# A change to a kernel

A Trainium2 kernel in raw Bass. Each change is traced through the code before it is run; then its result is given, and at the end why.

## The inputs

The reference program's inputs, by name, type and shape:

~~~text
L0_attn_x: float32 [1, 4096, 256]
L0_attn_ln1_g: float32 [256]
L0_attn_ln1_b: float32 [256]
L0_attn_Wqkv: float32 [256, 768]
L0_attn_bqkv: float32 [768]
L0_attn_Wo: float32 [256, 256]
L0_attn_bo: float32 [256]
L0_attn_ln2_g: float32 [256]
L0_attn_ln2_b: float32 [256]
L0_attn_W1: float32 [256, 1024]
L0_attn_b1: float32 [1024]
L0_attn_W2: float32 [1024, 256]
L0_attn_b2: float32 [256]
L0_ffn_rw: float32 [8, 256]
L0_ffn_rb: float32 [8]
L0_ffn_w1: float32 [8, 256, 1024]
L0_ffn_b1: float32 [8, 1024]
L0_ffn_w2: float32 [8, 1024, 256]
L0_ffn_b2: float32 [8, 256]
L0_ffn_sw1: float32 [256, 1024]
L0_ffn_sb1: float32 [1024]
L0_ffn_sw2: float32 [1024, 256]
L0_ffn_sb2: float32 [256]
~~~

## The kernel

This version passes the check below. Parts that the changes do not touch are left out, as marked.

~~~python
import numpy as np
import concourse.bass as bass
from concourse import mybir
from contextlib import ExitStack
F32, BF16, I32 = mybir.dt.float32, mybir.dt.bfloat16, mybir.dt.int32
F32R = mybir.dt.float32r
ACT, ALU, AX = mybir.ActivationFunctionType, mybir.AluOpType, mybir.AxisListType
P = 128
N, D = 4096, 256
H, HD = 16, 16
F, E = 1024, 8
NT = N // P
CH = 512
NC = N // CH
TPC = CH // P
EPS = 1e-5
def root_steps(nc, dve, made, out, var, root, t):
    sem, n = made
    steps = (lambda: nc.vector.reciprocal(out, root),
# ... lines 20 to 23 left out
    for step in steps:
# ... lines 25 to 28 left out
def product(nc, out, lhs, rhs, pick_l, pick_r, n, ready=None):
    terms = [(b, l, r) for b in range(n) for l, r in ((0, 0), (0, 1), (1, 0))]
    for at, (b, l, r) in enumerate(terms):
        if ready and (l, r) == (0, 0):
            ready(b)
        mm = nc.tensor.matmul(out, pick_l(lhs[l], b), pick_r(rhs[r], b), start=(at == 0), stop=(at == len(terms) - 1))
    return mm
def project_tokens(nc, io, scratch, keep):
    x, wqkv, rwT = io["x"], io["wqkv"], io["rwT"]
    with ExitStack() as ctx:
        sb = lambda name, shape, dt=F32: ctx.enter_context(nc.sbuf_tensor("proj_" + name, shape, dt))
        sem = lambda name: ctx.enter_context(nc.semaphore("proj_" + name))
        X = XN = keep["XN"]
        XNs = sb("XNs", [P, TPC, D])
        XNN = sb("XNN", [P, TPC, D])
        XT = sb("XT", [P, 2, CH])
# ... lines 45 to 47 left out
        RW = sb("RW", [P, 2, E])
# ... lines 49 to 55 left out
        QS = sb("QS", [P, 2, 2 * D])
        QR = sb("QR", [P, TPC, 2 * D])
# ... lines 58 to 68 left out
        WRAW = [flat(buf)[:, 0:3 * D] for buf in (QS, YS)]
# ... lines 70 to 85 left out
        ps = ctx.enter_context(nc.psum_tensor("psA", [P, 8, CH], F32))
        TB, QKB, VB, QTB = 0, 2, 4, 6
# ... lines 88 to 99 left out
        consts, first_part = sem("consts"), sem("first_part")
        x_in = [sem(f"x_in{c}") for c in range(NC // 2)]
        xv = x.rearrange("o (t p) d -> p (o t) d", p=P)
        with nc.Block() as block:
            @block.sync
            def _(sp):
                for c in range(NC):
                    sp.dma_start(X[:, TPC * c:TPC * (c + 1), :], xv[:, TPC * c:TPC * (c + 1), :]).then_inc(x_in[c // 2], 16)
                for dst, src in ((WRAW[0], wqkv[0:P, :]),
# ... lines 109 to 112 left out
                                 (BQ[:, :], io["bqkv"].rearrange("(a n) -> a n", a=1).broadcast_to([P, 3 * D])),
                                 (RB[:, :], io["rb"].rearrange("(a n) -> a n", a=1).broadcast_to([P, E])),
# ... lines 115 to 117 left out
                                 (SB2[:, :], io["sb2"].rearrange("(a n) -> a n", a=1).broadcast_to([P, D]))):
# ... lines 119 to 121 left out
                for buf, half in ((QB, 0), (QC, 1)):
                    sp.dma_start(buf[:, :, :].rearrange("p a b -> p (a b)").rearrange("p (f d) -> p f d", d=D),
                                 io["sw2"].rearrange("(h f p) d -> h p f d", p=P, h=2)[half, :, :, :]).then_inc(s2_in, 16)
                with sp.Fori(0, NC) as c:
# ... lines 126 to 138 left out
                sp.wait_ge(y_out, 16 * (NC + 1))
                for half in range(2):
                    sp.wait_ge(v_out[half], 16 * (NT // 2 + 1))
                for u in range(4):
                    sp.wait_ge(p_out[u], 16 * (NC + 1))
            @block.gpsimd
            def _(pool):
                nc.gpsimd.memset(ident[:, :], 0.0).then_inc(consts, 1)
                nc.gpsimd.memset(VA[:, :, :, :], 0.0).then_inc(consts, 1)
                pool.wait_ge(consts, 2)
                nc.gpsimd.affine_select(out=ident[:, :], in_=ident[:, :], compare_op=ALU.not_equal, fill=1.0,
                                        base=0, pattern=[[-1, P]], channel_multiplier=1).then_inc(va_ok, 1)
# ... lines 151 to 155 left out
                with pool.Fori(0, NC) as c:
                    for j in range(TPC):
                        pool.wait_ge(qk_biased, TPC * c + j + 1)
                        pool.wait_ge(rotated, TPC * c + j + 1)
                        nc.gpsimd.tensor_tensor(
                            QC[:, j % 2, :].rearrange("p (h d) -> p h d", d=HD),
                            QB[:, j % 2, :].rearrange("p (h d) -> p h d", d=HD),
                            COS[:, bass.ds(TPC * c + j, 1), :].broadcast_to([P, 2 * H, HD]), ALU.mult).then_inc(cosed, 1)
            @block.vector
            def _(dve):
# ... lines 166 to 172 left out
                for c in range(NC):
                    dve.wait_ge(x_in[c // 2], 32)
                    for t in range(TPC * c, TPC * (c + 1)):
                        nc.vector.bn_stats(ST[:, t, :], X[:, t, :]).then_inc(stats, 1)
# ... lines 177 to 183 left out
                for t in range(NT):
                    nc.vector.tensor_scalar(XN[:, t, :], X[:, t, :], MV[:, t, 0:1], R1[:, t:t + 1],
# ... lines 186 to 200 left out
                def rotate(c, j):
                    dve.wait_ge(cosed, TPC * c + j + 1)
                    dve.wait_ge(sined, 2 * (TPC * c + j + 1))
                    nc.vector.tensor_tensor(QR[:, j, :], QC[:, j % 2, :], QS[:, j % 2, :], ALU.add).then_inc(rotated, 1)
# ... lines 205 to 215 left out
                with dve.Fori(0, NC) as c:
                    for j in range(TPC):
# ... lines 218 to 232 left out
                        qs = QS[:, j % 2, :].rearrange("p (h d) -> p h d", d=HD)
                        for lo, hi in ((0, HD // 2), (HD // 2, 0)):
                            nc.vector.tensor_tensor(qs[:, :, lo:lo + HD // 2], qb[:, :, hi:hi + HD // 2],
                                                    SIN[:, bass.ds(TPC * c + j, 1), lo:lo + HD // 2].broadcast_to([P, 2 * H, HD // 2]),
# ... lines 237 to 255 left out
            def _(act):
# ... lines 257 to 286 left out
                with act.Fori(0, NC) as c:
                    stage_first((c + 1) % NC * TPC)
                    stage_second((c + 1) % NC * TPC)
# ... lines 290 to 300 left out
            def _(pe):
                def transposes(c, hidden):
                    for v, (src, need) in enumerate(((XNs, 1), (XNN, 5))):
                        pe.wait_ge(chunk_in, 5 * c + need)
                        for k in range(2):
                            if hidden is not None:
                                pe.wait_ge(h_act, hidden - 3 + 2 * v + k)
                            for j in range(TPC):
                                mm = nc.tensor.transpose(ps[:, TB + 2 * v + k, j * P:(j + 1) * P], src[:, j, k * P:(k + 1) * P], ident[:, :])
                            mm.then_inc(xposed, 1)
# ... lines 311 to 315 left out
                with pe.Fori(0, NC) as c:
                    pe.wait_ge(xt_ready, 4 * c + 4)
                    pe.wait_ge(nx_lo, 2 * (c + 1))
                    for j in range(TPC):
                        tok = slice(j * P, (j + 1) * P)
# ... lines 321 to 330 left out
                        for k in range(2):
                            mm = nc.tensor.matmul(ps[:, VB + j % 2, D:D + E], XT[:, k, tok], RW[:, k, :], start=(k == 0), stop=(k == 1))
                        mm.then_inc(v_ps, 1)
# ... lines 334 to 343 left out
                    for j in range(TPC):
                        pe.wait_ge(low_made, 4 * c + j + 1)
                        for i in range(TPC):
                            if j == 0:
                                pe.wait_ge(rotated, TPC * c + i + 3)
                            mm = nc.tensor.transpose(ps[:, QTB + j % 2, i * P:(i + 1) * P], QR[:, i, j * P:(j + 1) * P], ident[:, :])
                        mm.then_inc(qt_ps, 1)
# ... lines 351 to 357 left out
def routing(nc, ctx, scratch, keep, ps):
    CAP = N // E
    sb = lambda name, shape, dt=F32: ctx.enter_context(nc.sbuf_tensor("route_" + name, shape, dt))
    sem = lambda name: ctx.enter_context(nc.semaphore("route_" + name))
# ... lines 362 to 384 left out
    consts, cum, link, ohb, slots, sent = sem("r_consts"), sem("r_cum"), sem("r_link"), sem("r_ohb"), sem("r_slots"), sem("r_sent")
    zeroed, zeroed_row = sem("r_zeroed"), sem("r_zeroed_row")
    over_t = lambda ap: ap.rearrange("p (a e) -> p a e", a=1).broadcast_to([P, NT, E])
    over_e = lambda ap: ap.rearrange("p (t a) -> p t a", a=1).broadcast_to([P, NT, E])
# ... lines 389 to 392 left out
    def constants(pool):
        nc.gpsimd.memset(tri[:, :], 1.0).then_inc(consts, 1)
        nc.gpsimd.memset(ones[:, :], 1.0).then_inc(consts, 1)
        nc.gpsimd.memset(ZR[:, :], 0.0).then_inc(zeroed_row, 1)
        pool.wait_ge(consts, 2)
        nc.gpsimd.affine_select(out=tri[:, :], in_=tri[:, :], compare_op=ALU.is_gt, fill=0.0, base=0,
                                pattern=[[1, P]], channel_multiplier=-1).then_inc(consts, 1)
        nc.gpsimd.iota(TOKI[:, :], pattern=[[P, NT]], base=0, channel_multiplier=1).then_inc(consts, 1)
# ... lines 401 to 405 left out
                                         in_=keep["XN"][:, t, :], in_offset=None).then_inc(sent, 16)
        pool.wait_ge(sent, 16 * NT)
    def count(pe):
        for i in range(2):
            pe.wait_ge(ohb, i + 1)
            pe.wait_ge(consts, 4)
            rhs = OHB[:, i, :, :].rearrange("p t e -> p (t e)")
            nc.tensor.matmul(ps[:, 2 * i, 0:NT * E], tri[:, :], rhs, start=True, stop=True).then_inc(cum, 1)
            nc.tensor.matmul(ps[:, 2 * i + 1, 0:NT * E], ones[:, :], rhs, start=True, stop=True).then_inc(cum, 1)
    def choose(dve):
        v = nc.vector
        made = [0]
        def link_up(ins):
            made[0] += 1
            ins.then_inc(link, 1)
            dve.wait_ge(link, made[0])
        def first_of(logits, i):
            link_up(v.tensor_reduce(M[:, :], logits[:, :, :], AX.X, ALU.max))
            link_up(v.tensor_tensor(A[:, :, :], logits[:, :, :], over_e(M[:, :]), ALU.is_equal))
            link_up(v.tensor_tensor(A[:, :, :], A[:, :, :], over_t(W8[:, :]), ALU.mult))
            link_up(v.tensor_reduce(R[i][:, :], A[:, :, :], AX.X, ALU.max))
            link_up(v.tensor_tensor(OH[i][:, :, :], A[:, :, :], over_e(R[i][:, :]), ALU.is_equal))
        def places(i, out):
            psv = lambda b: ps[:, b, 0:NT * E].rearrange("p (t e) -> p t e", e=E)
            dve.wait_ge(cum, 2 * (i + 1))
            link_up(v.tensor_copy(B[:, :, :], psv(2 * i + 1)))
            for e in range(E):
                link_up(v.tensor_tensor_scan(INC[:, :, e], ONE[:, :], B[:, :, e], 0.0, ALU.mult, ALU.add))
            link_up(v.tensor_tensor(B[:, :, :], INC[:, :, :], B[:, :, :], ALU.subtract))
            link_up(v.tensor_tensor(POS[:, :, :], psv(2 * i), B[:, :, :], ALU.add))
        for e in range(E):
            link_up(v.memset(W8[:, e:e + 1], float(E - e)))
        link_up(v.memset(ONE[:, :], 1.0))
        first_of(LG, 0)
        v.tensor_copy(OHB[:, 0, :, :], OH[0][:, :, :]).then_inc(ohb, 1)
        link_up(v.scalar_tensor_tensor(B[:, :, :], OH[0][:, :, :], BIG, LG[:, :, :], ALU.mult, ALU.add))
        first_of(B, 1)
        places(0, POS)
        link_up(v.tensor_tensor(A[:, :, :], OH[0][:, :, :], POS[:, :, :], ALU.mult))
        link_up(v.tensor_reduce(PT1[:, :], A[:, :, :], AX.X, ALU.add))
        link_up(v.tensor_scalar(KEPT[:, :], PT1[:, :], float(CAP), None, ALU.is_lt))
        link_up(v.tensor_scalar(USED[:, :], INC[:, NT - 1, :], float(CAP), None, ALU.min))
        link_up(v.tensor_scalar(OVF[:, :], KEPT[:, :], -1.0, 1.0, ALU.mult, ALU.add))
        v.tensor_tensor(OHB[:, 1, :, :], OH[1][:, :, :], over_e(OVF[:, :]), ALU.mult).then_inc(ohb, 1)
        places(1, POS)
        link_up(v.tensor_tensor(A[:, :, :], POS[:, :, :], over_t(USED[:, :]), ALU.add))
        link_up(v.tensor_tensor(A[:, :, :], A[:, :, :], OH[1][:, :, :], ALU.mult))
        link_up(v.tensor_reduce(PT2[:, :], A[:, :, :], AX.X, ALU.add))
        link_up(v.tensor_scalar(T2[:, :], PT2[:, :], float(CAP), None, ALU.is_lt))
        link_up(v.tensor_tensor(T2[:, :], T2[:, :], OVF[:, :], ALU.mult))
        link_up(v.tensor_tensor(FB[:, :], OVF[:, :], T2[:, :], ALU.subtract))
        for r, pos, gate, out in ((R[0], PT1, KEPT, S1), (R[1], PT2, T2, S2)):
            link_up(v.tensor_scalar(out[:, :], r[:, :], -float(CAP), float(N), ALU.mult, ALU.add))
            link_up(v.tensor_tensor(out[:, :], out[:, :], pos[:, :], ALU.add))
            link_up(v.tensor_tensor(out[:, :], out[:, :], gate[:, :], ALU.mult))
        dve.wait_ge(consts, 4)
        link_up(v.tensor_copy(TOK[:, :], TOKI[:, :]))
        link_up(v.tensor_scalar(TOK[:, :], TOK[:, :], float(N), None, ALU.add))
        link_up(v.tensor_tensor(TOK[:, :], TOK[:, :], FB[:, :], ALU.mult))
        link_up(v.tensor_tensor(S1[:, :], S1[:, :], S2[:, :], ALU.add))
        link_up(v.tensor_tensor(S1[:, :], S1[:, :], TOK[:, :], ALU.add))
        link_up(v.tensor_copy(SLOT[:, :], S1[:, :]))
        link_up(v.tensor_scalar(S1[:, :], S1[:, :], float(N - 1), None, ALU.min))
        link_up(v.tensor_copy(TAKE[:, :], S1[:, :]))
        link_up(v.tensor_scalar(KEPT[:, :], FB[:, :], -1.0, 1.0, ALU.mult, ALU.add))
        dve.sem_inc(slots, 1)
    return zero_places, constants, send_rows, count, choose, zeroed_row, ZR
HG = 4
NG = H // HG
TILE = P // 2
MROW, MROWS = 32, 4
TERMS = ((0, 0, 0), (HD, 0, 1), (MROW + MROWS, 1, 0))
KROWS = HD * len(TERMS) + MROWS
BIG = -1e30
def key_blocks(c):
    full = [(kb, 0) for kb in range(TPC * c + 1)]
    short = [(TPC * c + r, r) for r in reversed(range(1, TPC))]
    order = []
    for at, unit in enumerate(full):
        order.append(unit)
# ... lines 486 to 496 stand in the diff
        upto.append([])
        for k, (_, r) in enumerate(units[i]):
            room = min(room, 1.0) + PACE * (TPC - r) / TPC
            while at < end(i + 1 + AHEAD) and room >= cost[at]:
                room -= cost[at]
                at += 1
            if k >= len(units[i]) - 3:
                at = max(at, end(i + 2))
            if (i, k) == (LS - 1, len(units[i]) - 1):
                at = end(LS + AHEAD)
            upto[i].append(at)
    return upto
def attend(nc, io, scratch, keep):
    qk = scratch["qkp"].rearrange("s (w g b t d) n -> s w g t d b n", w=2, g=NG, b=2, t=2)
    vv = scratch["v"].rearrange("(t p) (g n) -> g p t n", p=P, g=NG)
    ao = scratch["ao"].rearrange("(g h d) n -> g h d n", g=NG, h=HG)
    den = scratch["den"].rearrange("(g h) n -> g h n", g=NG)
# ... lines 514 to 520 stand in the diff
    s_base = [1 + sum(2 * len(u) + 1 for u in units[:i]) for i in range(LS + 1)]
    u_base = [sum(len(u) for u in units[:i]) for i in range(LS + 1)]
    j_base = [sum(len(j) for j in jobs[:i]) for i in range(LS + 1)]
    ahead = [(m, n) for m in range(LS + AHEAD) for n in range(len(jobs[m % LS]))]
    upto = max_pass_pace(steps, units, jobs, j_base)
    RING = 3
    rows_at = lambda i: len(units[i]) - 2
    s_of = lambda i, k, pair: s_base[i] + 2 * k + pair + (1 if k > rows_at(i) else 0)
    s_rows = lambda i: s_base[i] + 2 * (rows_at(i) + 1)
    with ExitStack() as ctx:
        sb = lambda name, shape, dt=F32: ctx.enter_context(nc.sbuf_tensor("attn_" + name, shape, dt))
        sem = lambda name: ctx.enter_context(nc.semaphore("attn_" + name))
# ... lines 533 to 547 stand in the diff
        kv_in = [[sem(f"kv{w}_in{c}") for c in range(NC)] for w in range(2)]
        rows_set, early, consts, masks, ones_made, ones_in, stepped = sem("rows_set"), sem("early"), sem("consts"), sem("masks"), sem("ones_made"), sem("ones_in"), sem("stepped")
        scored, expd, pv_done, ou_ready = sem("scored"), sem("expd"), sem("pv_done"), sem("ou_ready")
        maxed, reduced, negmax, mparts = sem("maxed"), sem("reduced"), sem("negmax"), sem("mparts")
        ou_out = [sem("ou_out0"), sem("ou_out1")]
        zero_places, constants, send_rows, count, choose, zero_row, ZR = routing(nc, ctx, scratch, keep, ps)
        zeros_row = ZR[0:MROWS, :].rearrange("p (a n) -> p a n", a=1).broadcast_to([MROWS, 2 * CH // D, D])
        with nc.Block() as block:
            @block.sync
            def _(sp):
                def load_q(group, i):
                    c = steps[i % LS][1]
                    for t in range(2):
                        for r, a, _ in TERMS:
                            sp.dma_start(QS[TILE * t + r:TILE * t + r + HD, i % 4, :, :].bitcast(F32),
                                         qk[a, 0, bass.ds(group, 1), t, :, :, c * CH:(c + 1) * CH].rearrange("g d b n -> (g d) b n")).then_inc(q_in[i % 4], 16)
                        sp.dma_start(QS[TILE * t + MROW:TILE * t + MROW + MROWS, i % 4, :, :].bitcast(F32).rearrange("p b (x n) -> p (b x) n", n=D),
                                     zeros_row).then_inc(q_in[i % 4], 16)
                def load_k(w, group, c):
                    for t in range(2):
                        for r, _, a in TERMS:
                            sp.dma_start(KS[w][TILE * t + r:TILE * t + r + HD, :, c * CH:(c + 1) * CH].bitcast(F32),
                                         qk[a, 1, bass.ds(group, 1), t, :, :, c * CH:(c + 1) * CH].rearrange("g d b n -> (g d) b n")).then_inc(kv_in[w][c], 16)
                def load_v(w, group, c):
                    sp.dma_start(V[w][:, TPC * c:TPC * (c + 1), :],
                                 vv[bass.ds(group, 1), :, TPC * c:TPC * (c + 1), :].rearrange("g p t n -> (g p) t n")).then_inc(kv_in[w][c], 16)
                def store_sums(first, i):
                    w, c = steps[i]
                    for h in range(HG):
                        sp.dma_start(ao[bass.ds(first + w, 1), h, :, c * CH:(c + 1) * CH].rearrange("g r n -> (g r) n"),
                                     OU[32 * h:32 * h + HD, i % 2, :]).then_inc(ou_out[i % 2], 16)
                        sp.dma_start(den[bass.ds(first + w, 1), h:h + 1, c * CH:(c + 1) * CH].rearrange("g r n -> (g r) n"),
                                     OU[32 * h + HD:32 * h + HD + 1, i % 2, :]).then_inc(ou_out[i % 2], 16)
                sp.wait_ge(ones_made, 4)
# ... lines 582 to 589 stand in the diff
                        load_q(0, c)
                    load_k(0, 0, c)
                    load_v(0, 0, c)
                zero_places(sp)
                sp.dma_start(keep["W1"][:, :, :], io["w1"][0, :, :].rearrange("(k p) f -> p k f", p=P)).then_inc(early, 16)
                sp.dma_start(keep["W2"][:, :, :], io["w2"][0, :, :].rearrange("(f p) d -> p f d", p=P)).then_inc(early, 16)
                with sp.Fori(0, NG // 2) as g:
                    here = sp.snap(g * 2)
                    after = sp.snap((g + 1) % (NG // 2) * 2)
                    for i in range(LS):
                        sp.wait_ge(scored, g * S_PER + s_base[i])
                        sp.sem_inc(stepped, 1)
                        load_q(here + steps[i + 1 + AHEAD][0] if i + 1 + AHEAD < LS else after, i + 1 + AHEAD)
                        if i == 0:
                            sp.wait_ge(pv_done, g * U_PER + RING)
                            sp.sem_inc(stepped, 1)
                            for c in range(NC):
                                load_k(1, here + 1, c)
                                load_v(1, here + 1, c)
                        if i == NC + 1:
                            sp.wait_ge(pv_done, g * U_PER + RING + u_base[NC])
                            sp.sem_inc(stepped, 1)
                            for c in range(NC):
                                load_k(0, after, c)
                                load_v(0, after, c)
                        if i > 0:
                            sp.wait_ge(ou_ready, g * LS + i + 1)
                            sp.sem_inc(stepped, 1)
                            store_sums(here, i - 1)
                    sp.wait_ge(ou_ready, g * LS + LS + 1)
                    sp.sem_inc(stepped, 1)
                    store_sums(here, LS - 1)
                sp.wait_ge(early, 32)
                for half in range(2):
                    sp.wait_ge(ou_out[half], 32 * HG * (NG * NC // 2 + 1))
                for s in range(4):
                    sp.wait_ge(q_in[s], 128 * (LS // 4 * (NG // 2) + (1 if s <= AHEAD else 0)))
                for c in range(NC):
                    for w in range(2):
                        sp.wait_ge(kv_in[w][c], 112 * (NG // 2 + 1 - w))
            @block.gpsimd
            def _(pool):
                for b in range(2):
                    nc.gpsimd.memset(ONES[:, b, :], float(b)).then_inc(ones_made, 1)
                pool.wait_ge(ones_made, 2)
                for b in range(2):
# ... lines 636 to 671 stand in the diff
                        pe.wait_ge(expd, used)
                    for t in range(2):
                        for j in range(TPC):
                            mm = nc.tensor.matmul(ps[TILE * t + MROW:TILE * t + MROW + MROWS, 2 * (s % 2), j * P:(j + 1) * P],
                                                  MH[:, i % 4, j, t, :, :].rearrange("p b s -> p (b s)"), idb[:, :], start=True, stop=True)
                    mm.then_inc(scored, 1)
                def scores(g, i, k, pair):
                    w, c = steps[i]
                    kb, r = units[i][k]
                    s = s_of(i, k, pair)
                    if s > 1:
                        pe.wait_ge(expd, g * S_PER + s - 1)
                    if k == 0 and pair == 0:
                        pe.wait_ge(rows_set, g * LS + i + 1)
                        pe.wait_ge(expd, g * S_PER + (s_rows(i - 1) if i > 0 else 0) + 1)
                    for t in range(2):
                        rows = slice(TILE * t, TILE * t + KROWS)
# ... lines 689 to 696 stand in the diff
                    kb, r = units[i][k]
                    pe.wait_ge(expd, g * S_PER + s_of(i, k, 1) + 1)
                    if k == 0:
                        pe.wait_ge(ou_ready, g * LS + i + 1)
                    u = u_base[i] + k
                    for h in range(HG):
                        mm = nc.tensor.matmul(ps[32 * h:32 * (h + 1), PV, r * P:CH], V[w][:, kb, 32 * h:32 * (h + 1)],
                                              PB[:, u % RING, h, r * P:CH], start=(k == 0), stop=(k == len(units[i]) - 1))
                    mm.then_inc(pv_done, 1)
# ... lines 706 to 716 stand in the diff
                    at = j_base[AHEAD]
                    for i in range(LS):
                        def ask(count):
# ... lines 720 to 726 stand in the diff
                            scores(g, i, k, 0)
                            ask(at + new // 4)
                            scores(g, i, k, 1)
                            ask(upto[i][k] - new // 2)
                            if k == rows_at(i):
                                max_rows(i + 1, s_rows(i), g * S_PER + s_rows(i) - 1, g * LS + i + 2)
                            if behind is not None:
                                weigh(g, *behind)
                            behind = (i, k)
                            ask(upto[i][k])
                    weigh(g, *behind)
            @block.scalar
            def _(act):
                def rows(i, s, need):
                    act.wait_ge(scored, need)
                    for t in range(2):
                        rows = slice(TILE * t + MROW, TILE * t + MROW + MROWS)
                        nc.scalar.activation(QS[rows, i % 4, :, :], ps[rows, 2 * (s % 2):2 * (s % 2) + 1, :].broadcast_to([MROWS, 2, CH]),
                                             ACT.Copy).then_inc((rows_set, expd)[t], 1)
                def sums(g, i):
                    act.wait_ge(pv_done, RING + g * U_PER + u_base[i + 1])
                    act.wait_ge(ou_out[i % 2], 32 * HG * (g * (LS // 2) + i // 2 + 1))
                    nc.scalar.activation(OU[:, i % 2, :], ps[:, PV, :], ACT.Copy).then_inc(ou_ready, 1)
                act.sem_inc(ou_out[0], 32 * HG)
                act.sem_inc(ou_out[1], 32 * HG)
                act.wait_ge(q_in[0], 128)
                rows(0, 0, 1)
                with act.Fori(0, NG // 2) as g:
                    for i in range(LS):
                        for k in range(len(units[i])):
                            kb, r = units[i][k]
                            u = u_base[i] + k
                            for pair in range(2):
                                s = s_of(i, k, pair)
                                act.wait_ge(scored, g * S_PER + s + 1)
                                if pair == 0:
                                    act.wait_ge(pv_done, g * U_PER + u + 1)
                                nc.scalar.activation(PB[:, u % RING, 2 * pair:2 * pair + 2, r * P:CH],
                                                     ps[:, 2 * (s % 2):2 * (s % 2) + 2, r * P:CH], ACT.Exp, scale=HD ** -0.5).then_inc(expd, 1)
                            if k == rows_at(i):
                                rows(i + 1, s_rows(i), g * S_PER + s_rows(i) + 1)
                            if k == 0 and i > 0:
                                sums(g, i - 1)
                    sums(g, LS - 1)
# ... lines 771 to 780 stand in the diff
                        dve.wait_ge(mparts, before)
                    slot = m % 4
                    nc.vector.tensor_reduce(NM[:, slot, :], MX[:, slot, :, 0:steps[m % LS][1] + 1], AX.X, ALU.max, negate=True).then_inc(negmax, 1)
                    dve.wait_ge(negmax, 2 * before + 1)
                    nm = NM[:, slot, :].rearrange("p (j b t) -> p j t b", b=2, t=2)
                    nc.vector.tensor_copy(MH[:, slot, :, :, :, 0], nm).then_inc(negmax, 1)
                    dve.wait_ge(negmax, 2 * before + 2)
                    nc.vector.tensor_tensor(MH[:, slot, :, :, :, 1], nm, MH[:, slot, :, :, :, 0], ALU.subtract).then_inc(mparts, 1)
                choose(dve)
                for m in range(AHEAD):
                    for n, job in enumerate(jobs[m], j_base[m]):
                        reduce_job(m, n, n + 1, job)
                    finish(m, j_base[m + 1], m)
                with dve.Fori(0, NG // 2) as g:
                    for m in range(AHEAD, LS + AHEAD):
                        first = j_base[m] if m < LS else J_PER + j_base[m - LS]
                        dve.wait_ge(negmax, 2 * (g * LS + m))
                        for off, job in enumerate(jobs[m % LS], first):
                            reduce_job(m, off, g * J_PER + off + 1, job)
                        finish(m, g * J_PER + first + len(jobs[m % LS]), g * LS + m)
def networks(nc, io, scratch, keep, kind):
    experts, dense = kind == "experts", kind == "dense"
    FBK = F // P
    KX = D // P
    QW = 4
    with ExitStack() as ctx:
        sb = lambda name, shape, dt=F32: ctx.enter_context(nc.sbuf_tensor(f"{name}_{kind}", shape, dt))
        sem = lambda name: ctx.enter_context(nc.semaphore(f"{kind}_{name}"))
        EB = E if experts else 1
        XI = sb("XI", [P, TPC, D])
        XF = sb("XF", [P, KX, CH])
        XH, XL = sb("XH", [P, KX, CH], F32R), sb("XL", [P, KX, CH], F32R)
        W1, W2, W1H, W1L, W2H, W2L = [keep[name] for name in ("W1", "W2", "W1H", "W1L", "W2H", "W2L")]
        B1 = sb("B1", [P, EB, FBK])
        B2 = sb("B2", [P, EB, D])
        HT = sb("HT", [P, FBK, CH])
        HH, HL = sb("HH", [P, FBK, CH], F32R), sb("HL", [P, FBK, CH], F32R)
        Y = sb("Y", [P, TPC, D])
        X1, MV, ident = keep["XN"], keep["MV"], keep["ident"]
        ps = ctx.enter_context(nc.psum_tensor(f"ps_{kind}", [P, 8, CH], F32))
        TB, YB, OB = 0, 4, (6, 7, 2, 3)
        b_in, x_in, w2_hi, w2_lo = sem("b_in"), sem("x_in"), sem("w2_hi"), sem("w2_lo")
        xposed, x_sb, x_hi, x_lo = sem("xposed"), sem("x_sb"), sem("x_hi"), sem("x_lo")
        h_ps, h_act, h_hi, h_lo = sem("h_ps"), sem("h_act"), sem("h_hi"), sem("h_lo")
        y_ps, y_taken, y_done, y_out = sem("y_ps"), sem("y_taken"), sem("y_done"), sem("y_out")
        stepped = sem("stepped")
        if experts:
            w1_in, w1_hi, w1_lo, w2_in = sem("w1_in"), sem("w1_hi"), sem("w1_lo"), sem("w2_in")
            AO, DN, AT = sb("AO", [P, 2, CH]), sb("DN", [P, 2, CH]), sb("AT", [P, 2, CH])
            RC = sb("RC", [P, CH])
            WO, BO = sb("WO", [P, 2, D]), sb("BO", [P, D])
            ST = sb("ST", [P, NT, 6])
            wo_in, den_in, inv, inv_out, ao_in = sem("wo_in"), sem("den_in"), sem("inv"), sem("inv_out"), sem("ao_in")
            at_ready, o_ps, o_sum, x1_ready, st_ready, mv_ready = sem("at"), sem("o_ps"), sem("o_sum"), sem("x1"), sem("st"), sem("mv")
        if dense:
            G2 = sb("G2", [P, 2, KX])
            SD, VE, RD, TN = [sb(n, [P, NT]) for n in ("SD", "VE", "RD", "TN")]
            XR = sb("XR", [P, TPC, D])
            YS, YG = sb("YS", [P, TPC, D]), sb("YG", [P, TPC, D])
            G = sb("G", [P, TPC, D])
            TI = sb("TI", [P, TPC], I32)
            xi_ready, y_sum = sem("xi"), sem("y_sum")
            index, indexed, root, product_made, ys_in, yg_in, kept, mixed, gated = sem("index"), sem("indexed"), sem("root"), sem("product"), sem("ys_in"), sem("yg_in"), sem("kept"), sem("mixed"), sem("gated")
        nb = 2 if experts else 4
        row = lambda ap, n: ap.rearrange("(a n) -> a n", a=1).broadcast_to([P, n])
        tile = lambda buf, i, j: buf[:, bass.ds(TPC * i + j, 1), :].rearrange("p a d -> p (a d)")
        quarter = lambda w, q: w[:, :, :].rearrange("p a b -> p (a b)")[:, q * KX * F // QW:(q + 1) * KX * F // QW]
        with nc.Block() as block:
            @block.sync
            def _(sp):
                def load_x(i):
                    sp.dma_start(XI[:, :, :], scratch["xs"][bass.ds(i * CH, CH), :].rearrange("(j p) d -> p j d", p=P)).then_inc(x_in, 16)
                def load_sums(i):
                    sp.dma_start(AO[:, :, :], scratch["ao"].rearrange("(k p) n -> p k n", p=P)[:, :, bass.ds(i * CH, CH)]).then_inc(ao_in, 16)
                    for h in range(H):
                        r = h % (H // 2) * HD
                        sp.dma_start(DN[r:r + HD, h // (H // 2), :], scratch["inv"][h:h + 1, bass.ds(i * CH, CH)].broadcast_to([HD, CH])).then_inc(ao_in, 16)
                sp.sem_inc(y_ps, TPC)
                sp.sem_inc(y_done, TPC)
                if experts:
# ... lines 861 to 879 left out
                with sp.Fori(0, NC) as i:
                    after = sp.snap((i + 1) % NC)
# ... lines 882 to 908 left out
                sp.wait_ge(y_out, 16 * (NC + 1))
                if experts:
                    sp.wait_ge(x_in, 16 * (NC + 1))
                    sp.wait_ge(ao_in, 16 * (H + 1) * (NC + 1))
                    sp.wait_ge(w1_in, 16 * (NC + 1))
                    sp.wait_ge(w2_in, 16 * (NC + 1))
            @block.gpsimd
            def _(pool):
# ... lines 917 to 925 left out
                with pool.Fori(0, NC) as i:
# ... lines 927 to 948 left out
            def _(pe):
                def transposes():
                    for k in range(KX):
                        for j in range(TPC):
                            mm = nc.tensor.transpose(ps[:, TB + k, j * P:(j + 1) * P], XI[:, j, k * P:(k + 1) * P], ident[:, :])
                        mm.then_inc(xposed, 1)
                pe.wait_ge(*((x_in, 16) if experts else (xi_ready, TPC)))
                transposes()
                with pe.Fori(0, NC) as i:
# ... lines 958 to 967 left out
                    if experts:
                        pe.wait_ge(at_ready, 2 * (i + 2))
                        for j in range(TPC):
# ... lines 971 to 975 left out
                            for k in range(2):
                                mm = nc.tensor.matmul(ps[:, OB[j], 0:D], AT[:, k, j * P:(j + 1) * P], WO[:, k, :], start=(k == 0), stop=(k == 1))
                            mm.then_inc(o_ps, 1)
# ... lines 979 to 985 left out
            def _(act):
# ... lines 987 to 1009 left out
                with act.Fori(0, NC) as i:
# ... lines 1011 to 1028 left out
            def _(dve):
# ... lines 1030 to 1056 left out
                with dve.Fori(0, NC) as i:
# ... lines 1058 to 1062 left out
                    if dense:
                        dve.wait_ge(xposed, KX * (i + 1))
                        center((i + 1) % NC)
                    cut(HT, HH, HL, FBK, FBK * i, h_act, h_hi, h_lo)
                    if dense:
                        dve.wait_ge(ys_in, 16 * (i + 1))
                        dve.wait_ge(yg_in, 16 * TPC * (i + 1))
                        for j in range(TPC):
                            at = bass.ds(TPC * i + j, 1)
                            nc.vector.tensor_scalar(YG[:, j, :], YG[:, j, :], keep["KEPT"][:, at], None, ALU.mult).then_inc(kept, 1)
                        for j in range(TPC):
                            at = bass.ds(TPC * i + j, 1)
                            dve.wait_ge(kept, TPC * i + j + 1)
                            nc.vector.scalar_tensor_tensor(YS[:, j, :], YS[:, j, :], keep["FB"][:, at], YG[:, j, :], ALU.mult, ALU.add).then_inc(mixed, 1)
# ... lines 1077 to 1116 left out
        sb = lambda name, shape, dt=F32: ctx.enter_context(nc.sbuf_tensor(name, shape, dt))
# ... lines 1118 to 1156 left out
~~~

## The check

Each version is built for the chip and then run in the instruction-level simulator with its race detector on. The run must end, and the outputs must be finite and agree with the reference within bounds. A version can fail by a data race, a semaphore race, a deadlock, NaN or inf, wrong values, a read of memory that it has not written, or a refusal by the build. The simulator fills memory that was never written with NaN and refuses most reads of bytes that still belong to an earlier tile.

## Change 1, to the kernel above

~~~diff
--- before.py
+++ after.py
@@ -486,11 +486,14 @@
         if at < len(short) and c > 0:
             order.append(short[at])
     return order if c > 0 else full + short
+def diagonal_jobs(c):
+    wide = [(j, (t, t + 2), c) for j in range(TPC // 2) for t in range(2)]
+    return wide + [(j, (h,), c) for j in range(TPC // 2, TPC) for h in range(HG)]
 AHEAD = 2
 PACE = 4.5
 def max_pass_pace(steps, units, jobs, j_base):
     LS = len(steps)
-    cost = [(TPC if kc < steps[m % LS][1] else j + 1) / TPC for m in range(LS + AHEAD) for j, _, kc in jobs[m % LS]]
+    cost = [len(hs) * (TPC if kc < steps[m % LS][1] else j + 1) / TPC for m in range(LS + AHEAD) for j, hs, kc in jobs[m % LS]]
     end = lambda m: j_base[m] if m <= LS else j_base[LS] + j_base[m - LS]
     at, room, upto = end(AHEAD), 0.0, []
     for i in range(LS):
@@ -514,7 +517,7 @@
     steps = [(0, c) for c in range(NC)] + [(1, c) for c in reversed(range(NC))]
     LS = len(steps)
     units = [key_blocks(c) for _, c in steps]
-    jobs = [[(j, h, kc) for kc in range(c + 1) for j in range(TPC) for h in range(HG)] for _, c in steps]
+    jobs = [[(j, (h,), kc) for kc in range(c) for j in range(TPC) for h in range(HG)] + diagonal_jobs(c) for _, c in steps]
     S_PER = sum(2 * len(u) + 1 for u in units)
     J_PER = sum(len(j) for j in jobs)
     U_PER = sum(len(u) for u in units)
@@ -533,15 +536,16 @@
         KS = [sb(f"KS{w}", [P, 2, N], F32R) for w in range(2)]
         V = [sb(f"V{w}", [P, NT, HG * 2 * HD]) for w in range(2)]
         QS = sb("QS", [P, 4, 2, CH], F32R)
-        ONES = sb("ONES", [MROWS, 2, CH])
+        ONES = sb("ONES", [MROWS, 2, P])
         PB = sb("PB", [P, RING, HG, CH])
         MX = sb("MX", [P, 4, TPC * HG, NC])
         NM = sb("NM", [P, 4, TPC * HG])
         MH = sb("MH", [P, 4, TPC, 2, 2, 2], BF16)
         OU = sb("OU", [P, 2, CH])
         idb = sb("idb", [P, P], BF16)
-        mask_qk = sb("mask_qk", [P, P], BF16)
-        mask_kq = sb("mask_kq", [P, P], BF16)
+        later_qk = [sb(f"later_qk{half}", [P, P], BF16) for half in range(2)]
+        later_kq = [sb(f"later_kq{half}", [P, P], BF16) for half in range(2)]
+        hide = sb("hide", [P, 2, TILE], BF16)
         ps = ctx.enter_context(nc.psum_tensor("psB", [P, 8, CH], F32))
         PV, MB = 4, 5
         q_in = [sem(f"q_in{s}") for s in range(4)]
@@ -582,8 +586,8 @@
                 for w in range(2):
                     for t in range(2):
                         for b in range(2):
-                            sp.dma_start(KS[w][TILE * t + MROW:TILE * t + MROW + MROWS, b, :].bitcast(F32).rearrange("p (x n) -> p x n", n=CH),
-                                         ONES[:, b:b + 1, :].broadcast_to([MROWS, NC, CH])).then_inc(ones_in, 16)
+                            sp.dma_start(KS[w][TILE * t + MROW:TILE * t + MROW + MROWS, b, :].bitcast(F32).rearrange("p (x n) -> p x n", n=P),
+                                         ONES[:, b:b + 1, :].broadcast_to([MROWS, NT, P])).then_inc(ones_in, 16)
                 sp.wait_ge(zero_row, 1)
                 for c in range(NC):
                     if c <= AHEAD:
@@ -636,36 +640,63 @@
                     nc.gpsimd.memset(ONES[0:2, b, :], float(1 - b)).then_inc(ones_made, 1)
                 constants(pool)
                 nc.gpsimd.memset(idb[:, :], 0.0).then_inc(consts, 1)
-                nc.gpsimd.memset(mask_qk[:, :], 0.0).then_inc(consts, 1)
-                nc.gpsimd.memset(mask_kq[:, :], 0.0).then_inc(consts, 1)
+                nc.gpsimd.memset(hide[:, :, :], 0.0).then_inc(masks, 1)
+                for half in range(2):
+                    nc.gpsimd.memset(later_qk[half][:, :], 1.0).then_inc(masks, 1)
+                    nc.gpsimd.memset(later_kq[half][:, :], 1.0).then_inc(masks, 1)
                 pool.wait_ge(consts, 3)
+                pool.wait_ge(masks, 5)
                 nc.gpsimd.affine_select(out=idb[:, :], in_=idb[:, :], compare_op=ALU.not_equal, fill=1.0, base=0,
                                         pattern=[[-1, P]], channel_multiplier=1).then_inc(masks, 1)
-                nc.gpsimd.affine_select(out=mask_qk[:, :], in_=mask_qk[:, :], compare_op=ALU.is_ge, fill=BIG, base=0,
-                                        pattern=[[-1, P]], channel_multiplier=1).then_inc(masks, 1)
-                nc.gpsimd.affine_select(out=mask_kq[:, :], in_=mask_kq[:, :], compare_op=ALU.is_ge, fill=BIG, base=0,
-                                        pattern=[[1, P]], channel_multiplier=-1).then_inc(masks, 1)
-                pool.wait_ge(masks, 3)
+                for t in range(2):
+                    rows = slice(TILE * t, TILE * (t + 1))
+                    nc.gpsimd.affine_select(out=hide[rows, :, :], in_=hide[rows, :, :], compare_op=ALU.not_equal, fill=BIG, base=0,
+                                            pattern=[[0, 2], [-1, TILE]], channel_multiplier=1).then_inc(masks, 1)
+                    for half in range(2):
+                        nc.gpsimd.affine_select(out=later_qk[half][rows, :], in_=later_qk[half][rows, :], compare_op=ALU.is_gt, fill=0.0,
+                                                base=TILE * half, pattern=[[-1, P]], channel_multiplier=1).then_inc(masks, 1)
+                        nc.gpsimd.affine_select(out=later_kq[half][rows, :], in_=later_kq[half][rows, :], compare_op=ALU.is_gt, fill=0.0,
+                                                base=-TILE * half, pattern=[[1, P]], channel_multiplier=-1).then_inc(masks, 1)
                 send_rows(pool)
             @block.tensor
             def _(pe):
                 def max_job(reads, i, off, job, used, q_need):
-                    j, h, kc = job
+                    j, hs, kc = job
                     w, c = steps[i % LS]
                     width = CH if kc < c else P * (j + 1)
-                    if h == 0 and j == 0 and kc == 0:
+                    if hs[0] == 0 and j == 0 and kc == 0:
                         pe.wait_ge(q_in[i % 4], q_need)
-                    if h == 0 and j == 0:
+                    if hs[0] == 0 and j == 0:
                         pe.wait_ge(kv_in[w][kc], 112 * (reads + 1))
                     if used is not None:
                         pe.wait_ge(reduced, used)
                     bank = MB + off % 3
-                    rows, b = slice(TILE * (h % 2), TILE * (h % 2) + KROWS), h // 2
-                    mm = nc.tensor.matmul(ps[:, bank, 0:width], QS[rows, i % 4, b, j * P:(j + 1) * P],
-                                          KS[w][rows, b, kc * CH:kc * CH + width], start=True, stop=(kc < c))
-                    if kc == c:
-                        mm = nc.tensor.matmul(ps[:, bank, width - P:width], idb[:, :], mask_qk[:, :], start=False, stop=True)
-                    mm.then_inc(maxed, 1)
+                    for at, h in enumerate(hs):
+                        rows, b = slice(TILE * (h % 2), TILE * (h % 2) + KROWS), h // 2
+                        mm = nc.tensor.matmul(ps[:, bank, at * width:(at + 1) * width], QS[rows, i % 4, b, j * P:(j + 1) * P],
+                                              KS[w][rows, b, kc * CH:kc * CH + width], start=True, stop=(kc < c))
+                    return mm
+                def hide_later_keys(off, job, half):
+                    j, hs, _ = job
+                    t, n, width = hs[0] % 2, len(hs), P * (j + 1)
+                    first = width - P + TILE * half
+                    out = ps[:, MB + off % 3, 0:n * width].rearrange("p (h n) -> p h n", h=n)[:, :, first:first + TILE]
+                    rows = slice(TILE * t, TILE * (t + 1))
+                    return nc.tensor.matmul(out, later_qk[half][rows, :], hide[rows, 0:n, :], start=False, stop=(half == 1))
+                def max_jobs(reads, i, off, at, used, q_need):
+                    if at % 2 == 1 and jobs[i % LS][at][2] == steps[i % LS][1]:
+                        return
+                    if jobs[i % LS][at][2] < steps[i % LS][1]:
+                        max_job(reads, i, off, jobs[i % LS][at], used(0), q_need).then_inc(maxed, 1)
+                        return
+                    both = jobs[i % LS][at:at + 2]
+                    for n, job in enumerate(both):
+                        max_job(reads, i, off + n, job, used(n), q_need)
+                    for half in range(2):
+                        for n, job in enumerate(both):
+                            mm = hide_later_keys(off + n, job, half)
+                            if half == 1:
+                                mm.then_inc(maxed, 1)
                 def max_rows(i, s, used, need):
                     pe.wait_ge(mparts, need)
                     if used is not None:
@@ -689,8 +720,11 @@
                         mm = nc.tensor.matmul(ps[:, 2 * (s % 2) + t, r * P:CH], KS[w][rows, pair, kb * P:(kb + 1) * P],
                                               QS[rows, i % 4, pair, r * P:CH], start=True, stop=(kb < TPC * c))
                     if kb >= TPC * c:
-                        for t in range(2):
-                            mm = nc.tensor.matmul(ps[:, 2 * (s % 2) + t, r * P:(r + 1) * P], idb[:, :], mask_kq[:, :], start=False, stop=True)
+                        for half in range(2):
+                            for t in range(2):
+                                rows = slice(TILE * t, TILE * (t + 1))
+                                mm = nc.tensor.matmul(ps[:, 2 * (s % 2) + t, r * P + TILE * half:r * P + TILE * (half + 1)],
+                                                      later_kq[half][rows, :], hide[rows, 0, :], start=False, stop=(half == 1))
                     mm.then_inc(scored, 1)
                 def weigh(g, i, k):
                     w = steps[i][0]
@@ -706,11 +740,12 @@
                 pe.sem_inc(ou_ready, 1)
                 pe.sem_inc(pv_done, RING)
                 count(pe)
-                pe.wait_ge(masks, 3)
+                pe.wait_ge(masks, 15)
                 pe.wait_ge(ones_in, 16 * 8)
                 for m in range(AHEAD):
-                    for n, job in enumerate(jobs[m], j_base[m]):
-                        max_job(0, m, n, job, n - 2 if n > 2 else None, 128)
+                    for at in range(len(jobs[m])):
+                        off = j_base[m] + at
+                        max_jobs(0, m, off, at, lambda n: off + n - 2 if off + n > 2 else None, 128)
                 max_rows(0, 0, None, 1)
                 with pe.Fori(0, NG // 2) as g:
                     behind = None
@@ -720,7 +755,7 @@
                             nonlocal at
                             while at < count:
                                 m, n = ahead[at]
-                                max_job(g + m // LS, m, at, jobs[m % LS][n], g * J_PER + at - 2, 128 * (LS // 4 * g + m // 4 + 1))
+                                max_jobs(g + m // LS, m, at, n, lambda more: g * J_PER + at + more - 2, 128 * (LS // 4 * g + m // 4 + 1))
                                 at += 1
                         for k in range(len(units[i])):
                             new = upto[i][k] - at
@@ -771,10 +806,12 @@
             @block.vector
             def _(dve):
                 def reduce_job(m, off, need, job):
-                    j, h, kc = job
-                    w = CH if kc < steps[m % LS][1] else P * (j + 1)
+                    j, hs, kc = job
+                    n, w = len(hs), CH if kc < steps[m % LS][1] else P * (j + 1)
+                    first = HG * j + hs[0]
                     dve.wait_ge(maxed, need)
-                    nc.vector.tensor_reduce(MX[:, m % 4, HG * j + h, kc:kc + 1], ps[:, MB + off % 3, 0:w], AX.X, ALU.max).then_inc(reduced, 1)
+                    nc.vector.tensor_reduce(MX[:, m % 4, first:first + 2 * n - 1:2, kc], ps[:, MB + off % 3, 0:n * w].rearrange("p (h n) -> p h n", h=n),
+                                            AX.X, ALU.max).then_inc(reduced, 1)
                 def finish(m, all_jobs, before):
                     dve.wait_ge(reduced, all_jobs)
                     if not isinstance(before, int) or before > 0:
~~~

### Trace

1. The hunks in order.
- `diagonal_jobs` is new, and `cost` gains the factor `len(hs)`.
- `jobs` now holds tuples of heads, with wide jobs on the diagonal.
- `ONES` shrinks to [4, 2, P]. `mask_qk` and `mask_kq` give way to `later_qk[2]`, `later_kq[2]` and `hide`.
- The DMA of `ONES` into `KS` repeats NT times over P columns.
- Pool: the memsets of the new buffers increment `masks`, `pool.wait_ge(masks, 5)` is added, the selects run per half and per t, and the final `pool.wait_ge(masks, 3)` goes.
- PE: `max_job` writes one or two heads into banks 5 to 7, and `hide_later_keys` and `max_jobs` are new.
- `scores` masks by halves in banks 0 to 3.
- PE waits for `masks` 15. The prologue and `ask` call `max_jobs`.
- DVE: `reduce_job` reduces n heads into a stepped slice of `MX`.

2. Jobs. For c = 0, `wide` is (0,(0,2)), (0,(1,3)), (1,(0,2)), (1,(1,3)), followed by 8 single jobs for j = 2 and 3: 12 in all. For c = 1 there are 16 full jobs and then 12. The diagonal begins at 16c, which is even, and 12 is even, so the pairs (at, at+1) never straddle its end. `max_jobs` returns for odd diagonal positions, and the even one issues both. Every job increments `maxed` once.

3. Does a pair cut by `ask` break an order? If `count` ends after an even position, the pair has already been issued. The odd turn then only advances `at`. PE only runs ahead by one job, and `used(1)` still guards the bank. For a steady pair at `off`, the second job waits for `reduced` at off+1-2 = off-1, so job off-2, which used the same bank (off+1) mod 3, has been reduced. DVE needs only earlier `maxed` counts for that. The count closes this.

4. Widths and the `MX` slice. A wide j = 1 job has width 256, and two heads fill 512 fp32, exactly one bank. Its `first` is 4 or 5 and the slice is first:first+3:2, giving columns 4, 6 or 5, 7. A single j = 3, h = 3 job gives 15:16:2, one column. The shapes agree with the [P, n, w] input reduced over X.

5. `ONES`. NT × P = 32 × 128 = 4096 columns, equal to N. All of `ONES` is memset through the slice `ONES[:, b, :]` with `ones_made`, and SP waits for 4. Space: `ONES` drops from 4096 to 1024 bytes a partition. The masks go from 512 to 1024 + 256. The net effect is a saving.

6. Pool semaphores, counted by hand. `constants(pool)` increments the `consts` local to `routing`, made by `sem("r_consts")`, up to 4. The `consts` of `attend` is a different semaphore, named "attn_consts". Before the change it received increments from `idb`, `mask_qk` and `mask_kq`: 3, which met `pool.wait_ge(consts, 3)`.

7. After the change the lines are `nc.gpsimd.memset(idb[:, :], 0.0).then_inc(consts, 1)`, then `memset(hide...).then_inc(masks, 1)`, and four memsets of `later_*` that also increment `masks`. Only `idb` increments `consts`. The next line is still `pool.wait_ge(consts, 3)`. Is there any other increment of this semaphore? SP in `attend` uses `stepped` and DMA semaphores. PE increments `ou_ready`, `pv_done`, `scored`, `maxed`, and `cum` through `count`. ACT has `ou_out`, `rows_set`, `expd`, `ou_ready`. DVE has `reduced`, `negmax`, `mparts`, and through `choose` `link`, `ohb`, `slots`. The Block of `attend` is covered by printed lines and the diff, except for `zero_places` and part of `send_rows`, which are closures of `routing`. Neither is handed the `consts` of `attend`, and inside `routing` the name is its own. The value stays at 1, and Pool never gets past this wait.

8. What follows from that wait. The 5 memsets bring `masks` to 5, but the selects come after the wait. PE runs `count(pe)` and stops at `pe.wait_ge(masks, 15)` with `masks` at 5. `scored` then stays at zero, so ACT stands at `rows(0, 0, 1)`. DVE finishes `choose` and stands at `maxed`. SP cannot pass its wait on `scored` beyond the start of the loop. No engine can raise `consts`.

9. Is 15 the right count for the selects, if they were reached? 5 memsets, 1 for `idb`, and for each t one `hide` and four `later_*`, so 5 + 1 + 10 = 16. The wait leaves out the last select, `later_kq[1][64:128]`, which PE reads in the diagonal branch of `scores`. No later PE wait names a Pool increment. That would be a possible race, but PE never meets it.

10. Accumulation in a wide job. Head 0 is written at columns 0..w with `start=True`, then head 2 at w..2w of the same bank, also with `start=True`. The Trainium skill's PSUM page says the second start clears the written bits of the whole bank in the written quadrants. `hide_later_keys` then writes over head 0's columns with `start=False`: its first half finds the bits clear and overwrites the scores with the mask. The maximum of that head would then be taken partly from mask values. Whether the output would leave its bounds on a chip is uncertain, since the subtracted row need only be near the maximum. This too lies behind the wait of step 8.

11. Mask arithmetic. `later_qk[half][p, q]` is 1 where p mod 64 + 64·half > q, and `hide` holds BIG on its diagonal in each 64-row half, so the product puts BIG on keys later than the query. For `later_kq`, base −64·half with pattern +1 keeps q' − p − 64·half > 0: BIG where key q' is later than query 64·half + p. The direction is right in both. The contraction is over 64 rows starting at 0 or 64, with operands in the same rows.

12. Weighing. Three faults stand on the page. The unmet `consts` wait holds on every schedule and precedes both the short `masks` count and the cleared bits. The operand shapes give no clear ground for a refusal by the build. The forecast is that Pool waits for ever at `consts` ≥ 3 with the value 1, and the other engines stop behind it.

Verdict before the run: it deadlocks (chance of passing: 2 in 100).

### Result

The version deadlocked.

~~~text
DeadlockException: Deadlock detected!
simulate(): machine quiescent with 19 timeline(s) still parked — deadlock:
  core 0 I-13375: parked on SemWait { wait: SyncWait { sync_type: semaphore, id: 177, ant_name: Some("attn_scored"), wait_mode: sem_ge_imm, wait_value: Some(1), wait_reg: None }, receive_overhead_ns: 8 }
  core 0 I-1511: parked on SemWait { wait: SyncWait { sync_type: semaphore, id: 177, ant_name: Some("attn_scored"), wait_mode: sem_ge_reg, wait_value: None, wait_reg: Some("SP_tmp_1508") }, receive_overhead_ns: 0 }
  core 0 I-16865: parked on SemWait { wait: SyncWait { sync_type: semaphore, id: 181, ant_name: Some("attn_maxed"), wait_mode: sem_ge_imm, wait_value: Some(1), wait_reg: None }, receive_overhead_ns: 7 }
[cut]
~~~

## Trying a fix

Step 7's `consts` wait: parked `attn_scored` ≥ 1 and `attn_maxed` ≥ 1 match step 8; the message is cut before Pool. Supply a wait of 1, and mend steps 9 and 10. `J_PER` is now 1088, not 1152, so `off % 3` breaks at the wrap; two waits need one more reduction.

~~~diff
--- before.py
+++ after.py
@@ -645,5 +645,5 @@
                     nc.gpsimd.memset(later_qk[half][:, :], 1.0).then_inc(masks, 1)
                     nc.gpsimd.memset(later_kq[half][:, :], 1.0).then_inc(masks, 1)
-                pool.wait_ge(consts, 3)
+                pool.wait_ge(consts, 1)
                 pool.wait_ge(masks, 5)
                 nc.gpsimd.affine_select(out=idb[:, :], in_=idb[:, :], compare_op=ALU.not_equal, fill=1.0, base=0,
@@ -675,5 +675,5 @@
                         rows, b = slice(TILE * (h % 2), TILE * (h % 2) + KROWS), h // 2
                         mm = nc.tensor.matmul(ps[:, bank, at * width:(at + 1) * width], QS[rows, i % 4, b, j * P:(j + 1) * P],
-                                              KS[w][rows, b, kc * CH:kc * CH + width], start=True, stop=(kc < c))
+                                              KS[w][rows, b, kc * CH:kc * CH + width], start=(at == 0), stop=(kc < c))
                     return mm
                 def hide_later_keys(off, job, half):
@@ -741,5 +741,5 @@
                 pe.sem_inc(pv_done, RING)
                 count(pe)
-                pe.wait_ge(masks, 15)
+                pe.wait_ge(masks, 16)
                 pe.wait_ge(ones_in, 16 * 8)
                 for m in range(AHEAD):
@@ -756,5 +756,5 @@
                             while at < count:
                                 m, n = ahead[at]
-                                max_jobs(g + m // LS, m, at, n, lambda more: g * J_PER + at + more - 2, 128 * (LS // 4 * g + m // 4 + 1))
+                                max_jobs(g + m // LS, m, at, n, lambda more: g * J_PER + at + more - (1 if at + more < j_base[AHEAD] + 2 else 2), 128 * (LS // 4 * g + m // 4 + 1))
                                 at += 1
                         for k in range(len(units[i])):
~~~

Pool passes with one `idb` increment, and 16 covers every select. One start per wide bank leaves head 0's bits set, while the other head overwrites clear ones. At the wrap, jobs 40 and 41 reuse the banks of 1126 and 1127; their waits become `J_PER` + 39 and + 40, which DVE reaches unaided. The `start=False` first write of the second head and code left out are the remaining risks, smaller than the hope of passing. Chance of passing: 85 in 100.

The patched version failed with a data race.

~~~text
RaceCondition: Serialization hazard (Pool instruction with Q7 core 4 reading SBUF partitions 64-79 then Pool instruction with Q7 core 0 reading SBUF partitions 64-79): the earlier instruction is Pool instruction #69 and engine Pool is only synchronized with Pool instructions through #68 when the current instruction issues; two Q7 cores both reading, or both writing, the same 16 SBUF partitions at the same time can corrupt data and hang the Pool engine (seen on trn2 hardware). Make the Pool engine wait for the earlier instruction's completion before it issues the current one.
Earlier instruction:
I-3056 :  PL TensorScalarAffineSelect out=[dt.bfloat16@attn_idb_set:[[128, 128], [1, 128]]] in=[R[Pool_val_1065353216_3057], dt.bfloat16@attn_idb_set:[[128, 128], [1, 128]]] base=0 pattern=[[-1, 128]] channel_multiplier=1 compare_op=AluOpType.not_equal fill_value=nan  update:S[attn_masks]++1
[cut]
~~~

### A second try, on top of the first

The run shows the first fault gone: Pool is past `consts`, and a fault that it hid now shows. The excerpt prints `idb` as the earlier instruction, #69, with Pool synchronized only through #68; the later one is cut. Recounted, `pool.wait_ge(masks, 5)` covers the memsets. The select of `idb` starts at partition 0, so core 4 reads 64-79. The per-`t` selects added by the change start at 64 for t = 1, so core 0 reads 64-79, and nothing waits for `idb`. A repair needs `masks` ≥ 6 between them; placed straight after `idb`, no later increment can fill that count. The same slip lies after the loop: the change dropped the wait before `send_rows`, whose left-out part likely works on all partitions. A wait for 16 restores it.

~~~diff
--- before.py
+++ after.py
@@ -649,4 +649,5 @@
                 nc.gpsimd.affine_select(out=idb[:, :], in_=idb[:, :], compare_op=ALU.not_equal, fill=1.0, base=0,
                                         pattern=[[-1, P]], channel_multiplier=1).then_inc(masks, 1)
+                pool.wait_ge(masks, 6)
                 for t in range(2):
                     rows = slice(TILE * t, TILE * (t + 1))
@@ -658,4 +659,5 @@
                         nc.gpsimd.affine_select(out=later_kq[half][rows, :], in_=later_kq[half][rows, :], compare_op=ALU.is_gt, fill=0.0,
                                                 base=-TILE * half, pattern=[[1, P]], channel_multiplier=-1).then_inc(masks, 1)
+                pool.wait_ge(masks, 16)
                 send_rows(pool)
             @block.tensor
~~~

Five memsets and `idb` make 6, so both waits can be met: the ten selects of the loop bring 16. The selects for t = 0 and t = 1 both use cores 0 to 3, on disjoint partitions, so no pair of cores meets there. No semaphore is added and no count on PE changes. What remains unproved is the part behind Pool: the start flags in the wide banks and the tighter waits at the wrap, both recounted but not yet shown by a run. Chance of passing: 83 in 100.

The patched version passed the check.

The run confirms that the printed hazard is gone and the waits can all be met. The wait for 6 cures it; the patched version was not run on a chip. Not tested alone are the start flags, the tighter waits at the wrap and the wait for 16. That last one rests on a guess at left-out lines of `send_rows` and may be more order than needed. At the wrap, only a later turn of `g` needs the extra reduction. In the first turn, jobs 40 and 41 reuse the banks of jobs 37 and 38, which the old waits covered.

## Why change 1 failed

The deciding rule, that a wait needs enough increments, comes from the code. Before the change the memsets of `idb`, `mask_qk` and `mask_kq` supplied the three. A chip would hang too: the Trainium skill's page on debugging hangs lists unsatisfiable semaphore waits as a cause of hangs.

The second fault has its own rule, given by the run's message: two Q7 cores may not both read, or both write, the same 16 partitions at the same time. The cores of a Pool compute instruction are counted from the operand's start partition, so instructions with different starts can put two cores on one group. The Trainium skill's GPSIMD page adds that consecutive Pool instructions are no barrier between cores. Before the change the three selects all started at partition 0 and covered all 128. Each core thus kept its own partitions, and no wait between them was needed.

The trace in hindsight. The forecast was right. Step 7 decided it, and step 8's `scored` and `maxed` waits match the message.

The trace missed the fault that the first try then met. Step 1 lists the selects per half and per t, and step 11 checks their arithmetic, but neither asks which Q7 cores a select that starts at partition 64 uses.

Step 10 is true but names only the first half. Half 0 writes columns w-128 to w-64 and half 1 writes w-64 to w, so both find head 0's bits clear and overwrite. Its effect was not run; the patched version lacks this fault, through `start=(at == 0)`. Step 9's count of 16 is right, and the patched version waits for 16.

Step 3 looked only at pairs and missed the turn of the `g` loop. `J_PER` falls from 1152 to 1088, which is not a multiple of 3, while the bank is still `MB + off % 3` with `off` starting again at `j_base[AHEAD]` = 40. Unpatched, the first job of the second turn waits for `reduced` at 1126, which does not cover job 1126 of the first turn, in the same bank. The patched version guards this, but no run reached the unguarded turn. Step 12's list of three faults is therefore at least two short.

To carry over. When a change removes instructions or moves their `then_inc` to another semaphore, recount every increment of the old semaphore, by object and not by name, against each wait that remains. Recount the new semaphore's total as well. When it splits a Pool instruction by partitions, check which Q7 cores the new start partitions put on the same group of 16.
